# A change to a kernel

A Trainium2 kernel in raw Bass. Each change is traced through the code before it is run; then its result is given, and at the end why.

## The inputs

From the reference program:

~~~python
kernel_name = 'mk_conv_preact_d2_conv_nhwc768_r4_aff2fd'
~~~

The reference program's inputs, by name, type and shape:

~~~text
x: float32 [1, 16, 16, 192]
L0_conv_wq: float32 [192, 192]
L0_conv_bq: float32 [192]
L0_conv_wk: float32 [192, 192]
L0_conv_bk: float32 [192]
L0_conv_wv: float32 [192, 192]
L0_conv_bv: float32 [192]
L0_conv_wo: float32 [192, 192]
L0_conv_bo: float32 [192]
L0_conv_rel_pos_h: float32 [31, 16]
L0_conv_rel_pos_w: float32 [31, 16]
L1_conv_W_qkv: float32 [576, 192]
L1_conv_b_qkv: float32 [576]
L1_conv_A_q: float32 [4, 192]
L1_conv_B_q: float32 [192, 4]
L1_conv_A_v: float32 [4, 192]
L1_conv_B_v: float32 [192, 4]
L1_conv_rel_h: float32 [31, 16]
L1_conv_rel_w: float32 [31, 16]
L1_conv_W_proj: float32 [192, 192]
L1_conv_b_proj: float32 [192]
~~~

## The kernel

This version passes the check below.

~~~python
from contextlib import ExitStack
import concourse.bass as bass
from concourse import mybir
F32 = mybir.dt.float32
F32R = mybir.dt.float32r
ALU = mybir.AluOpType
ACT = mybir.ActivationFunctionType
AX = mybir.AxisListType
LAYERS = 2
P = 128
HW = 16
T = HW * HW
TT = T // P
C = 192
CH = 96
NC = C // CH
NH = 12
D = C // NH
G4 = 4
NG = NH // G4
PAIRS = NH // 2
GROUP = C // 32
R = 2 * HW - 1
RANK = 4
EPS = 1e-5
SCALE = [float(D) ** 0.5, float(D) ** -0.5]
LORA_SCALE = 1.0 / RANK
VW = 32
def attention_layers(nc, x, w_in0, w_out0, w_in1, w_out1, lora, rel, out):
    ctx = ExitStack()
    with ctx:
        def sb(name, shape, dt=F32):
            return ctx.enter_context(nc.sbuf_tensor(name, shape, dt))
        def sem(name):
            return ctx.enter_context(nc.semaphore(name))
        ident = sb("ident", [P, P])
        ident_r = sb("ident_r", [P, P], F32R)
        busy = sb("busy", [P, P], mybir.dt.bfloat16)
        gavg = sb("gavg", [CH, CH])
        gdev = sb("gdev", [CH, CH])
        warm = sb("warm", [1, 1])
        pow_exp = sb("pow_exp", [CH, NC])
        onehot = sb("onehot", [P, HW, HW])
        head_mask = sb("head_mask", [P, G4])
        pick_q = sb("pick_q", [P, G4, 64], F32R)
        pick_k = sb("pick_k", [P, G4, 64], F32R)
        pick_rh = sb("pick_rh", [P, G4, 64], F32R)
        pick_rl = sb("pick_rl", [P, G4, 64], F32R)
        ones4_raw = sb("ones4_raw", [4, 2, P])
        ones4 = sb("ones4", [4, 2, P], F32R)
        win = [sb(f"win{l}", [CH + 1, NC, 3 * C]) for l in range(LAYERS)]
        wout = [sb(f"wout{l}", [P, 2, C]) for l in range(LAYERS)]
        lora_ab = sb("lora_ab", [RANK, 4, C])
        rel_raw = sb("rel_raw", [P, LAYERS, 2 * R])
        rel_hi = sb("rel_hi", [P, LAYERS, 2 * R], F32R)
        rel_lo = sb("rel_lo", [P, LAYERS, 2 * R], F32R)
        table = [sb(f"table{l}", [P, 2, 2, R, G4], F32R) for l in range(LAYERS)]
        xt = [sb(f"xt{l}", [CH, NC, T]) for l in range(LAYERS)]
        stats = sb("stats", [CH, LAYERS, NC, 6])
        mv = sb("mv", [CH, LAYERS, NC, 2])
        gmean = sb("gmean", [CH, LAYERS, NC])
        ev = sb("ev", [CH, LAYERS, NC])
        vare = sb("vare", [CH, LAYERS, NC])
        rstd = sb("rstd", [CH, LAYERS, NC])
        xn = sb("xn", [CH + 1, NC, T])
        zq = sb("zq", [P, NG, T], F32R)
        zk = sb("zk", [P, NG, T], F32R)
        va = sb("va", [P, TT, NH, VW])
        rr_hi = sb("rr_hi", [P, NG, T], F32R)
        rr_lo = sb("rr_lo", [P, NG, T], F32R)
        qs = sb("qs", [P, NH, T], F32R)
        ks = sb("ks", [P, NH, T], F32R)
        nm = sb("nm", [P, PAIRS, 2, TT])
        nmhl = sb("nmhl", [P, PAIRS, TT, 2, 2], F32R)
        nmt = sb("nmt", [4, PAIRS, T], F32R)
        pt = sb("pt", [P, PAIRS, 2, TT, T])
        ot = sb("ot", [P, NG, T])
        rinv = sb("rinv", [P, NG, TT, G4])
        on = sb("on", [P, TT, C])
        ont = sb("ont", [P, 2, T])
        res = sb("res", [P, TT, C])
        ps = ctx.enter_context(nc.psum_tensor("ps", [P, 8, 512], F32))
        ld_x, ld_rel, ld_lora, stored = (sem(n) for n in ("ld_x", "ld_rel", "ld_lora", "stored"))
        ld_win = [sem(f"ld_win{l}") for l in range(LAYERS)]
        ld_wout = [sem(f"ld_wout{l}") for l in range(LAYERS)]
        zeroed, made_ident, made_gavg, made_ones4, made_ones, made_va = (sem(n) for n in (
            "zeroed", "made_ident", "made_gavg", "made_ones4", "made_ones", "made_va"))
        made_gdev, made_mask, made_pick = (sem(n) for n in ("made_gdev", "made_mask", "made_pick"))
        pick_zero, made_keys, made_ident_r, made_busy = (sem(n) for n in (
            "pick_zero", "made_keys", "made_ident_r", "made_busy"))
        (gn_ps, qk_ps, v_ps, rel_ps, k_ps, q_ps, r_ps, s_ps, st_ps, nmt_ps, o_ps, oq_ps, ont_ps,
         y_ps, lora_ps) = (sem(n) for n in (
            "gn_ps", "qk_ps", "v_ps", "rel_ps", "k_ps", "q_ps", "r_ps", "s_ps", "st_ps", "nmt_ps",
            "o_ps", "oq_ps", "ont_ps", "y_ps", "lora_ps"))
        (warmed, xt_sb, relhi_sb, z_hi, rr_hi_sb, moved_act, nmt_sb, p_sb, ont_sb,
         ot_act, res_act) = (sem(n) for n in (
            "warmed", "xt_sb", "relhi_sb", "z_hi", "rr_hi_sb", "moved_act", "nmt_sb", "p_sb",
            "ont_sb", "ot_act", "res_act"))
        (rello_sb, tab_sb, bn, var_sb, ev_sb, mean_sb, xn_sb, z_lo, v_sb, rr_lo_sb, moved_dve,
         max_sb, nm_hi, nm_lo, ot_sb, ri_sb, on_sb, wl_sb, res_dve) = (sem(n) for n in (
            "rello_sb", "tab_sb", "bn", "var_sb", "ev_sb", "mean_sb", "xn_sb", "z_lo", "v_sb",
            "rr_lo_sb", "moved_dve", "max_sb", "nm_hi", "nm_lo", "ot_sb", "ri_sb", "on_sb",
            "wl_sb", "res_dve"))
        rstd_sb = sem("rstd_sb")
        X_BANK = [3, 4]
        GN_BANK, VAR_BANK = 6, [7, 2]
        V_BANK = [3, 0]
        REL_BANK = 4
        K_BANK, Q_BANK, R_BANK = [0, 1, 2], [3, 5, 2], [4, 6, 7]
        S_BANK = [0, 1]
        ST_BANK = [3, 5]
        O_BANK, NM_BANK = [2, 2, 1], 7
        ONT_BANK = [7, 2]
        Y_BANK = 3
        LORA_BANK = [0, 7]
        ACT_MOVES = [("k", 0, 0), ("k", 1, 0), ("k", 1, 1), ("k", 2, 0), ("k", 2, 1),
                     ("q", 0, 0), ("r", 0, 0), ("q", 1, 0), ("q", 1, 1), ("r", 1, 0), ("r", 1, 1),
                     ("r", 2, 0), ("r", 2, 1), ("q", 2, 0), ("q", 2, 1)]
        DVE_MOVES = [("k", 0, 1), ("q", 0, 1), ("r", 0, 1)]
        BUSY_WITH_MAXIMA = [8, 5]
        BUSY_AT_START = 33
        BUSY_BEFORE_MEANS, BUSY_BEFORE_VARIANCE, BUSY_BEFORE_QK = [0, 5], [8, 9], [17, 14]
        ON_ROWS = [P, C - P]
        out_tokens = out.rearrange("b h w c -> (b h w) c").rearrange("(t p) c -> p t c", p=P)
        block = ctx.enter_context(nc.Block())
        @block.sync
        def _(sp):
            sp.dma_start(xt[0][:, :, :], x.rearrange("(k p) t -> p k t", p=CH)).then_inc(ld_x, 16)
            for l, (w_in, w_out) in enumerate(((w_in0, w_out0), (w_in1, w_out1))):
                for ic in range(NC):
                    sp.dma_start(win[l][0:CH, ic, :], w_in[ic * CH:(ic + 1) * CH, :]).then_inc(ld_win[l], 16)
                sp.dma_start(win[l][CH:CH + 1, 0, :], w_in[C:C + 1, :]).then_inc(ld_win[l], 16)
                if l == 0:
                    sp.dma_start(rel_raw[:, :, :], rel).then_inc(ld_rel, 16)
                    sp.dma_start(lora_ab[:, :, :], lora).then_inc(ld_lora, 16)
                sp.dma_start(wout[l][:, 0, :], w_out[0:P, :]).then_inc(ld_wout[l], 16)
                sp.dma_start(wout[l][0:C - P, 1, :], w_out[P:C, :]).then_inc(ld_wout[l], 16)
                sp.dma_start(wout[l][C - P:C - P + 1, 1, :], w_out[C:C + 1, :]).then_inc(ld_wout[l], 16)
            sp.wait_ge(res_act, 1)
            sp.wait_ge(res_dve, 1)
            sp.dma_start(out_tokens, res[:, :, :]).then_inc(stored, 16)
            sp.wait_ge(stored, 16)
        def rel_src(which, half):
            v = ps[0:64, REL_BANK + 2 * which + half, 0:8 * NG * HW]
            if which == 0:
                return v.rearrange("p (h g w) -> p g h w", g=NG, w=HW)
            return v.rearrange("p (w g h) -> p g h w", g=NG, h=HW)
        def rel_dst(tile, which, half):
            v = tile[64 * which:64 * which + 64, :, :].rearrange("p g (h w) -> p g h w", w=HW)
            return v[:, :, 8 * half:8 * half + 8, :] if which == 0 else v[:, :, :, 8 * half:8 * half + 8]
        def chunk_rows(which, g):
            m = 64 * (g + NG * which)
            return ps[m % P:m % P + 64, m // P, 0:T]
        def move_args(l, move):
            kind, g, odd = move
            bank, tile, r, done = {"k": (K_BANK, ks, 0, k_ps), "q": (Q_BANK, qs, 0, q_ps),
                                   "r": (R_BANK, qs, 64, r_ps)}[kind]
            return (tile[r:r + 64, G4 * g + odd:G4 * g + odd + 3:2, :],
                    ps[64 * odd:64 * odd + 64, bank[g], :].rearrange("p (u t) -> p u t", t=T),
                    done, NG * l + g + 1)
        @block.gpsimd
        def _(pool):
            def inverse_deviation(l):
                pool.wait_ge(var_sb, l + 1)
                pool.tensor_tensor(rstd[:, l, :], vare[:, l, :], pow_exp[:, :],
                                   ALU.pow).then_inc(rstd_sb, 1)
            pool.memset(ident[:, :], 0.0).then_inc(zeroed, 1)
            pool.wait_ge(zeroed, 1)
            pool.affine_select(out=ident[:, :], in_=ident[:, :], compare_op=ALU.not_equal, fill=1.0,
                               base=0, pattern=[[-1, P]], channel_multiplier=1).then_inc(made_ident, 1)
            pool.memset(gavg[:, :], 1.0 / GROUP).then_inc(zeroed, 1)
            pool.wait_ge(zeroed, 2)
            gv = gavg[:, :].rearrange("p (g k) -> p g k", k=GROUP)
            pool.affine_select(out=gv, in_=gv, compare_op=ALU.is_ge, fill=0.0, base=0,
                               pattern=[[-GROUP, CH // GROUP], [0, GROUP]],
                               channel_multiplier=1).then_inc(zeroed, 1)
            pool.wait_ge(zeroed, 3)
            pool.affine_select(out=gv, in_=gv, compare_op=ALU.is_ge, fill=0.0, base=GROUP - 1,
                               pattern=[[GROUP, CH // GROUP], [0, GROUP]],
                               channel_multiplier=-1).then_inc(made_gavg, 1)
            pool.memset(pow_exp[:, :], -0.5).then_inc(zeroed, 1)
            pool.memset(onehot[:, :, :], 0.0).then_inc(zeroed, 1)
            for n, steps in enumerate(([-1, 0], [0, -1], [-1, 0], [0, -1])):
                pool.wait_ge(zeroed, 5 + n)
                pool.affine_select(out=onehot[:, :, :], in_=onehot[:, :, :], compare_op=ALU.not_equal,
                                   fill=1.0, base=-(64 + D * n), pattern=[[s_, HW] for s_ in steps],
                                   channel_multiplier=1).then_inc(zeroed, 1)
            inverse_deviation(0)
            pool.memset(va[:, :, :, D:VW], 0.0).then_inc(zeroed, 1)
            pool.memset(ones4_raw[:, :, :], 1.0).then_inc(zeroed, 1)
            pool.wait_ge(zeroed, 11)
            pool.memset(va[:, :, :, D:D + 1], 1.0).then_inc(made_va, 1)
            pool.affine_select(out=ones4_raw[:, :, :], in_=ones4_raw[:, :, :],
                               compare_op=ALU.is_ge, fill=0.0, base=0, pattern=[[-2, 2], [0, P]],
                               channel_multiplier=1).then_inc(zeroed, 1)
            pool.wait_ge(zeroed, 12)
            pool.affine_select(out=ones4[:, :, :], in_=ones4_raw[:, :, :],
                               compare_op=ALU.is_ge, fill=0.0, base=1, pattern=[[2, 2], [0, P]],
                               channel_multiplier=-1).then_inc(made_ones4, 1)
            inverse_deviation(1)
        @block.scalar
        def _(act):
            def copy(dst, src, scale=1.0):
                return act.activation(dst, src, ACT.Copy, scale=scale)
            def layer_input():
                for ic in range(NC):
                    act.wait_ge(bn, 4 + ic + 1)
                    copy(xt[1][:, ic, :], ps[0:CH, X_BANK[ic], 0:T]).then_inc(xt_sb, 1)
            act.activation(warm[:, :], nc.const_aps.scalar_like(0.0, warm[:, :]), ACT.Exp).then_inc(warmed, 1)
            act.wait_ge(made_ident, 1)
            by_head = ident[:, :].rearrange("p (s j c) -> p j s c", s=2, j=G4)
            by_pos = ident[:, :].rearrange("p (k j) -> p j k", j=G4)
            copy(ident_r[:, :], ident[:, :]).then_inc(made_ident_r, 1)
            for n in range(2):
                copy(pick_k[:, :, :].rearrange("p j (s r c) -> p r j s c", s=2, r=2)[:, n],
                     by_head).then_inc(made_pick, 1)
            act.wait_ge(ld_rel, 16)
            for l in range(LAYERS):
                copy(rel_hi[:, l, :], rel_raw[:, l, :], scale=1.0 / SCALE[l]).then_inc(relhi_sb, 1)
            for n in range(2):
                copy(pick_q[:, :, :].rearrange("p j (r s c) -> p r j s c", s=2, r=2)[:, n],
                     by_head).then_inc(made_pick, 1)
            copy(pick_rh[:, :, 0:32], by_pos).then_inc(made_pick, 1)
            copy(pick_rl[:, :, 32:64], by_pos).then_inc(made_pick, 1)
            def key_onehots(n):
                act.wait_ge(zeroed, 9)
                copy(ks[64:P, 3 * n:3 * n + 3, :], onehot[64:P, :, :].rearrange("p a b -> p (a b)")
                     .unsqueeze(1).to_broadcast([64, 3, T])).then_inc(made_keys, 1)
            def move(l, n):
                dst, src, done, count = move_args(l, ACT_MOVES[n])
                act.wait_ge(done, count)
                copy(dst, src).then_inc(moved_act, 1)
            def max_rows(l, p):
                act.wait_ge(nmt_ps, PAIRS * l + p + 1)
                copy(nmt[:, p, :], ps[0:4, NM_BANK, 0:T]).then_inc(nmt_sb, 1)
            def probabilities(l, p):
                act.wait_ge(st_ps, PAIRS * l + p + 1)
                act.activation(pt[:, p, :, :, :].rearrange("p a k t -> p a (k t)"),
                               ps[:, ST_BANK[p % 2]:ST_BANK[p % 2] + 2, :], ACT.Exp,
                               scale=SCALE[l]).then_inc(p_sb, 1)
            for l in range(LAYERS):
                if l == 0:
                    for n in range(3):
                        key_onehots(n)
                else:
                    layer_input()
                for which in range(2):
                    for g in range(NG):
                        act.wait_ge(qk_ps, 3 * l + (64 * (g + NG * which)) // P + 1)
                        copy((zq, zk)[which][0:64, g, :], chunk_rows(which, g)).then_inc(z_hi, 1)
                    if l == 0 and which == 1:
                        key_onehots(3)
                for which in range(2):
                    for half in range(2):
                        act.wait_ge(rel_ps, 4 * l + 2 * which + half + 1)
                        copy(rel_dst(rr_hi, which, half), rel_src(which, half)).then_inc(rr_hi_sb, 1)
                    if which == 0:
                        for n in range(3):
                            move(l, n)
                for n in range(3, 13):
                    move(l, n)
                max_rows(l, 0)
                for n in range(13, 15):
                    move(l, n)
                for p in range(PAIRS):
                    probabilities(l, p)
                    if p == 0:
                        max_rows(l, 1)
                    if p + 2 < PAIRS:
                        max_rows(l, p + 2)
                for n, r0 in ((2, 0), (3, 64)):
                    act.wait_ge(o_ps, 4 * l + n + 1)
                    copy(ot[r0:r0 + 64, 2, :], ps[r0:r0 + 64, O_BANK[2], 0:T]).then_inc(ot_act, 1)
                for kc in range(2):
                    act.wait_ge(ont_ps, 2 * l + kc + 1)
                    copy(ont[0:ON_ROWS[kc], kc, :],
                         ps[0:ON_ROWS[kc], ONT_BANK[kc], 0:T]).then_inc(ont_sb, 1)
            act.wait_ge(y_ps, NC + 1)
            copy(res[:, 0, :], ps[:, Y_BANK, 0:C]).then_inc(res_act, 1)
        @block.vector
        def _(dve):
            dve.memset(busy[:, :], 0.0).then_inc(made_busy, 1)
            dve.memset(xn[CH:CH + 1, 0, :], 1.0).then_inc(made_ones, 1)
            dve.memset(ont[C - P:C - P + 1, 1, :], 1.0).then_inc(made_ones, 1)
            dve.memset(pick_rh[:, :, 32:64].bitcast(F32), 0.0).then_inc(pick_zero, 1)
            dve.memset(pick_rl[:, :, 0:32].bitcast(F32), 0.0).then_inc(pick_zero, 1)
            dve.wait_ge(made_ident, 1)
            dve.tensor_reduce(head_mask[:, :], ident[:, :].rearrange("p (s j c) -> p j s c", s=2, j=G4),
                              AX.XY, ALU.add).then_inc(made_mask, 1)
            dve.wait_ge(made_gavg, 1)
            dve.tensor_tensor(gdev[:, :], ident[0:CH, 0:CH], gavg[:, :], ALU.subtract).then_inc(made_gdev, 1)
            def move(l, n):
                dst, src, done, count = move_args(l, DVE_MOVES[n])
                dve.wait_ge(done, count)
                dve.tensor_copy(dst, src).then_inc(moved_dve, 1)
            def normalise(l, g):
                dve.wait_ge(oq_ps, NG * l + g + 1)
                q = ps[:, O_BANK[g], T:2 * T].rearrange("p (t j d) -> p t j d", t=TT, j=G4)
                dve.reciprocal(rinv[:, g, :, :], q[:, :, :, D]).then_inc(ri_sb, 1)
                dve.wait_ge(ri_sb, NG * l + g + 1)
                dve.tensor_tensor(
                    on[:, :, 64 * g:64 * g + 64].rearrange("p t (j d) -> p t j d", d=D), q[:, :, :, 0:D],
                    rinv[:, g, :, :].unsqueeze(3).to_broadcast([P, TT, G4, D]), ALU.mult).then_inc(on_sb, 1)
            def maxima(l, p):
                for a in range(2):
                    dve.wait_ge(s_ps, NH * l + 2 * p + a + 1)
                    dve.tensor_reduce(nm[:, p, a, :], ps[:, S_BANK[a], :].rearrange("p (t k) -> p t k", k=T),
                                      AX.X, ALU.max, negate=True).then_inc(max_sb, 1)
                by_tile = nm[:, p, :, :].rearrange("p a t -> p t a")
                dve.wait_ge(max_sb, NH * l + 2 * p + 2)
                dve.tensor_copy(nmhl[:, p, :, :, 0], by_tile).then_inc(nm_hi, 1)
                dve.wait_ge(nm_hi, PAIRS * l + p + 1)
                dve.tensor_tensor(nmhl[:, p, :, :, 1], by_tile, nmhl[:, p, :, :, 0].bitcast(F32),
                                  ALU.subtract).then_inc(nm_lo, 1)
            def out_columns(l, g):
                dve.wait_ge(o_ps, 4 * l + g + 1)
                dve.tensor_copy(ot[:, g, :], ps[:, O_BANK[g], 0:T]).then_inc(ot_sb, 1)
            def values(l, t):
                dve.wait_ge(v_ps, TT * l + t + 1)
                dve.tensor_copy(va[:, t, :, 0:D], ps[:, V_BANK[t], 0:C].rearrange("p (h d) -> p h d", d=D)
                                ).then_inc(v_sb, 1)
            def lora(s):
                dve.wait_ge(ld_win[1], 48)
                dve.wait_ge(lora_ps, s + 1)
                cols = win[1][0:CH, :, 2 * s * C:(2 * s + 1) * C]
                dve.scalar_tensor_tensor(
                    out=cols, in0=ps[0:CH, LORA_BANK[s], 0:2 * C].rearrange("p (k n) -> p k n", k=NC),
                    scalar=LORA_SCALE, in1=cols, op0=ALU.mult, op1=ALU.add).then_inc(wl_sb, 1)
            for l in range(LAYERS):
                for ic in range(NC):
                    if l == 0:
                        dve.wait_ge(ld_x, 16)
                        source = xt[0][:, ic, :]
                    else:
                        dve.wait_ge(y_ps, ic + 1)
                        source = ps[0:CH, X_BANK[ic], 0:T]
                    dve.bn_stats(stats[:, l, ic, :], source).then_inc(bn, 1)
                for ic in range(NC):
                    dve.wait_ge(bn, 4 * l + ic + 1)
                    dve.bn_aggr(mv[:, l, ic, :], stats[:, l, ic, :]).then_inc(bn, 1)
                dve.wait_ge(bn, 4 * l + 4)
                dve.wait_ge(gn_ps, 2 * l + 1)
                for ic in range(NC):
                    dev = ps[0:CH, GN_BANK, 2 + ic:3 + ic]
                    dve.scalar_tensor_tensor(out=ev[:, l, ic:ic + 1], in0=dev, scalar=dev,
                                             in1=mv[:, l, ic, 1:2],
                                             op0=ALU.mult, op1=ALU.add).then_inc(ev_sb, 1)
                dve.tensor_copy(gmean[:, l, :], ps[0:CH, GN_BANK, 0:2]).then_inc(mean_sb, 1)
                dve.wait_ge(gn_ps, 2 * l + 2)
                dve.tensor_scalar(vare[:, l, :], ps[0:CH, VAR_BANK[l], 0:2], EPS, None,
                                  ALU.add).then_inc(var_sb, 1)
                dve.wait_ge(mean_sb, l + 1)
                if l == 1:
                    lora(0)
                    dve.wait_ge(xt_sb, NC)
                dve.wait_ge(rstd_sb, l + 1)
                for ic in range(NC):
                    dve.tensor_scalar(xn[0:CH, ic, :], xt[l][:, ic, :], gmean[:, l, ic:ic + 1],
                                      rstd[:, l, ic:ic + 1], ALU.subtract, ALU.mult).then_inc(xn_sb, 1)
                if l == 1:
                    lora(1)
                if l == 0:
                    dve.wait_ge(relhi_sb, LAYERS)
                    for k in range(LAYERS):
                        dve.scalar_tensor_tensor(out=rel_lo[:, k, :], in0=rel_raw[:, k, :],
                                                 scalar=1.0 / SCALE[k], in1=rel_hi[:, k, :].bitcast(F32),
                                                 op0=ALU.mult, op1=ALU.subtract).then_inc(rello_sb, 1)
                    dve.wait_ge(made_mask, 1)
                    for k in range(LAYERS):
                        dve.wait_ge(rello_sb, k + 1)
                        for part, half in enumerate((rel_hi, rel_lo)):
                            dve.tensor_tensor(
                                table[k][:, part, :, :, :].rearrange("p s r j -> p (s r) j"),
                                half[:, k, :].bitcast(F32).unsqueeze(2).to_broadcast([P, 2 * R, G4]),
                                head_mask[:, :].unsqueeze(1).to_broadcast([P, 2 * R, G4]),
                                ALU.mult).then_inc(tab_sb, 1)
                for which in range(2):
                    for g in range(NG):
                        z = (zq, zk)[which]
                        dve.wait_ge(z_hi, 6 * l + NG * which + g + 1)
                        dve.tensor_tensor(z[64:P, g, :], chunk_rows(which, g), z[0:64, g, :].bitcast(F32),
                                          ALU.subtract).then_inc(z_lo, 1)
                values(l, 0)
                for which in range(2):
                    for half in range(2):
                        n = 4 * l + 2 * which + half + 1
                        dve.wait_ge(rr_hi_sb, n)
                        dve.tensor_tensor(rel_dst(rr_lo, which, half), rel_src(which, half),
                                          rel_dst(rr_hi, which, half).bitcast(F32),
                                          ALU.subtract).then_inc(rr_lo_sb, 1)
                    if which == 0:
                        move(l, 0)
                move(l, 1)
                values(l, 1)
                move(l, 2)
                for p in range(PAIRS):
                    maxima(l, p)
                out_columns(l, 0)
                normalise(l, 0)
                out_columns(l, 1)
                normalise(l, 1)
                normalise(l, 2)
            dve.wait_ge(y_ps, NC + 2)
            dve.tensor_copy(res[:, 1, :], ps[:, Y_BANK + 1, 0:C]).then_inc(res_dve, 1)
        @block.tensor
        def _(pe):
            mm = pe.matmul
            def keep_busy(n, bank=5):
                for _ in range(n):
                    mm(ps[:, bank, 0:P], busy[:, :], busy[:, :], start=True, stop=True)
            pe.wait_ge(made_busy, 1)
            keep_busy(BUSY_AT_START)
            def group_means(l):
                pe.wait_ge(bn, 4 * l + 4)
                pe.wait_ge(made_gavg, 1)
                pe.wait_ge(made_gdev, 1)
                mm(ps[0:CH, GN_BANK, 0:2], gavg[:, :], mv[:, l, :, 0], start=True, stop=True)
                mm(ps[0:CH, GN_BANK, 2:4], gdev[:, :], mv[:, l, :, 0], start=True,
                   stop=True).then_inc(gn_ps, 1)
            def group_variance(l):
                pe.wait_ge(ev_sb, 2 * l + 2)
                mm(ps[0:CH, VAR_BANK[l], 0:2], gavg[:, :], ev[:, l, :], start=True,
                   stop=True).then_inc(gn_ps, 1)
            def moved(l, *moves):
                for engine_moves, signal in ((ACT_MOVES, moved_act), (DVE_MOVES, moved_dve)):
                    last = max((engine_moves.index(m) + 1 for m in moves if m in engine_moves), default=0)
                    if last:
                        pe.wait_ge(signal, len(engine_moves) * l + last)
            def both(kind, g):
                return (kind, g, 0), (kind, g, 1)
            def key_rows(l, g):
                if g == 0:
                    pe.wait_ge(made_pick, 2)
                    pe.wait_ge(z_lo, 6 * l + 6)
                for u in range(2):
                    last = mm(ps[:, K_BANK[g], u * T:(u + 1) * T],
                              pick_k[:, 2 * u:2 * u + 2, :].rearrange("p j n -> p (j n)"), zk[:, g, :],
                              start=True, stop=True)
                last.then_inc(k_ps, 1)
            def query_rows(l, g):
                if g == 0:
                    pe.wait_ge(made_pick, 6)
                    pe.wait_ge(v_sb, TT * l + 1)
                elif g == 1:
                    pe.wait_ge(rr_lo_sb, 4 * l + 4)
                else:
                    moved(l, *both("k", 2))
                for u in range(2):
                    last = mm(ps[:, Q_BANK[g], u * T:(u + 1) * T],
                              pick_q[:, 2 * u:2 * u + 2, :].rearrange("p j n -> p (j n)"), zq[:, g, :],
                              start=True, stop=True)
                last.then_inc(q_ps, 1)
            def relative_rows(l, g):
                pe.wait_ge(pick_zero, 2)
                if g > 0:
                    pe.wait_ge(rr_lo_sb, 4 * l + 4)
                else:
                    pe.wait_ge(rr_lo_sb, 4 * l + 1)
                for part, (pick, rr, split) in enumerate(((pick_rh, rr_hi, rr_hi_sb), (pick_rl, rr_lo, rr_lo_sb))):
                    pe.wait_ge(split, 4 * l + 4)
                    for u in range(2):
                        last = mm(ps[:, R_BANK[g], u * T:(u + 1) * T],
                                  pick[:, 2 * u:2 * u + 2, :].rearrange("p j n -> p (j n)"), rr[:, g, :],
                                  start=(part == 0 and u == 0), stop=(part == 1), skip_group_check=True)
                last.then_inc(r_ps, 1)
            def scores(l, p, heads=(0, 1)):
                if p == 0 and 0 in heads:
                    pe.wait_ge(made_keys, 4)
                    moved(l, *(m for g in range(NG) for m in both("k", g)))
                    pe.wait_ge(v_sb, TT * l + 2)
                moved(l, *both("q", p // 2), *both("r", p // 2))
                for a in heads:
                    if p >= 1:
                        pe.wait_ge(max_sb, NH * l + 2 * p + a - 1)
                    for t in range(TT):
                        last = mm(ps[:, S_BANK[a], t * T:(t + 1) * T],
                                  qs[:, 2 * p + a, t * P:(t + 1) * P], ks[:, 2 * p + a, :],
                                  start=True, stop=True)
                    last.then_inc(s_ps, 1)
            def scores_t(l, p):
                if p == 0:
                    moved(l, *both("q", 0), *both("r", 0))
                elif p == 1:
                    moved(l, *both("q", 1), *both("r", 1))
                else:
                    pe.wait_ge(p_sb, PAIRS * l + p - 1)
                for a in range(2):
                    for t in range(TT):
                        mm(ps[:, ST_BANK[p % 2] + a, t * T:(t + 1) * T],
                           ks[:, 2 * p + a, t * P:(t + 1) * P], qs[:, 2 * p + a, :],
                           start=(t == 0), stop=False, skip_group_check=True)
            def turn_max(l, p):
                if p == 0:
                    pe.wait_ge(made_ident_r, 1)
                    moved(l, *both("r", 2))
                else:
                    pe.wait_ge(nmt_sb, PAIRS * l + p)
                pe.wait_ge(nm_lo, PAIRS * l + p + 1)
                for t in range(TT):
                    last = mm(ps[0:4, NM_BANK, t * P:(t + 1) * P],
                              nmhl[:, p, t, :, :].rearrange("p a s -> p (a s)"), ident_r[:, :],
                              start=True, stop=True)
                last.then_inc(nmt_ps, 1)
            def add_max(l, p):
                if l == 0 and p == 0:
                    pe.wait_ge(made_ones4, 1)
                pe.wait_ge(nmt_sb, PAIRS * l + p + 1)
                for a in range(2):
                    for t in range(TT):
                        last = mm(ps[:, ST_BANK[p % 2] + a, t * T:(t + 1) * T], ones4[:, a, :], nmt[:, p, :],
                                  start=False, stop=True, skip_group_check=True)
                last.then_inc(st_ps, 1)
            def probs_v(l, n):
                g, heads = ((0, (0, 1, 2, 3)), (1, (0, 1, 2, 3)), (2, (0, 1)), (2, (2, 3)))[n]
                if n == 0:
                    moved(l, *both("q", 2))
                    pe.wait_ge(v_sb, TT * l + 2)
                    pe.wait_ge(made_va, 1)
                elif n == 1:
                    pe.wait_ge(on_sb, NG * l + 1)
                elif n == 2:
                    pe.wait_ge(max_sb, NH * l + NH)
                pe.wait_ge(p_sb, PAIRS * l + (2, 4, 5, 6)[n])
                for t in range(TT):
                    for j in heads:
                        last = mm(ps[32 * j:32 * j + 32, O_BANK[g], 0:T], va[:, t, G4 * g + j, :],
                                  pt[:, 2 * g + j // 2, j % 2, t, :], start=(t == 0), stop=(t == TT - 1))
                last.then_inc(o_ps, 1)
            def turn_out(l, g):
                if g < 2:
                    pe.wait_ge(ot_sb, 2 * l + g + 1)
                else:
                    pe.wait_ge(ot_act, 2 * l + 2)
                for t in range(TT):
                    last = pe.transpose(ps[:, O_BANK[g], T + t * P:T + (t + 1) * P],
                                        ot[:, g, t * P:(t + 1) * P], ident[:, :])
                last.then_inc(oq_ps, 1)
            def turn_on(l, kc):
                pe.wait_ge(on_sb, NG * l + 2 + kc)
                for t in range(TT):
                    last = pe.transpose(ps[0:ON_ROWS[kc], ONT_BANK[kc], t * P:(t + 1) * P],
                                        on[:, t, kc * P:kc * P + ON_ROWS[kc]], ident[:, :])
                last.then_inc(ont_ps, 1)
            def residual(l, m):
                pe.wait_ge(p_sb, PAIRS * l + PAIRS - 1)
                if l == 0:
                    mm(ps[0:CH, Y_BANK + m, 0:T], ident[0:CH, 0:CH], xt[0][:, m, :], start=True,
                       stop=False, skip_group_check=True)
                else:
                    pe.wait_ge(xt_sb, NC)
                    for ic in range(NC):
                        mm(ps[:, Y_BANK + m, ic * CH:(ic + 1) * CH], xt[1][:, ic, m * P:(m + 1) * P],
                           ident[0:CH, 0:CH], start=(ic == 0), stop=False, is_transpose=True,
                           skip_group_check=True)
            def output_product(l, kc, m):
                k = ON_ROWS[kc] + kc
                if l == 0:
                    return mm(ps[0:CH, Y_BANK + m, 0:T], wout[0][0:k, kc, m * CH:(m + 1) * CH],
                              ont[0:k, kc, :], start=False, stop=(kc == 1), skip_group_check=True)
                return mm(ps[:, Y_BANK + m, 0:C], ont[0:k, kc, m * P:(m + 1) * P],
                          wout[1][0:k, kc, :], start=False, stop=(kc == 1), skip_group_check=True)
            def lora_columns(s):
                pe.wait_ge(ld_lora, 16)
                for ic in range(NC):
                    last = mm(ps[0:CH, LORA_BANK[s], ic * C:(ic + 1) * C],
                              lora_ab[:, s, ic * CH:(ic + 1) * CH], lora_ab[:, 2 + s, :],
                              start=True, stop=True)
                last.then_inc(lora_ps, 1)
            def values(l, t):
                if t == 1:
                    moved(l, *both("k", 0))
                for ic in range(NC):
                    rows = CH + 1 - ic
                    last = mm(ps[:, V_BANK[t], 0:C], xn[0:rows, ic, t * P:(t + 1) * P],
                              win[l][0:rows, ic, 2 * C:3 * C], start=(ic == 0), stop=(ic == 1))
                last.then_inc(v_ps, 1)
            for l in range(LAYERS):
                if l == 1:
                    lora_columns(0)
                keep_busy(BUSY_BEFORE_MEANS[l])
                group_means(l)
                keep_busy(BUSY_BEFORE_VARIANCE[l])
                group_variance(l)
                if l == 1:
                    lora_columns(1)
                keep_busy(BUSY_BEFORE_QK[l])
                pe.wait_ge(xn_sb, 2 * l + 1)
                pe.wait_ge(made_ones, 2)
                pe.wait_ge(ld_win[l], 48)
                if l == 1:
                    pe.wait_ge(wl_sb, 1)
                for ic, m in ((0, 0), (0, 1), (1, 0), (1, 1), (0, 2), (1, 2)):
                    if (ic, m) == (1, 0):
                        pe.wait_ge(xn_sb, 2 * l + 2)
                    rows = CH + 1 - ic
                    last = mm(ps[:, m, 0:T], win[l][0:rows, ic, m * P:(m + 1) * P], xn[0:rows, ic, :],
                              start=(ic == 0), stop=(ic == 1))
                    if ic == 1:
                        last.then_inc(qk_ps, 1)
                if l == 1:
                    pe.wait_ge(wl_sb, 2)
                values(l, 0)
                if l == 0:
                    pe.wait_ge(tab_sb, 4)
                pe.wait_ge(z_lo, 6 * l + NG)
                for which in range(2):
                    for i in range(HW):
                        if which == 0:
                            moving = zq[:, :, i * HW:(i + 1) * HW]
                        else:
                            moving = zq[:, :, :].rearrange("p g (h w) -> p g h w", w=HW)[:, :, :, i]
                        b, c = REL_BANK + 2 * which + i // 8, (i % 8) * NG * HW
                        for part in range(2):
                            last = mm(ps[0:64, b, c:c + NG * HW],
                                      table[l][:, part, which, HW - 1 - i:2 * HW - 1 - i, :].rearrange(
                                          "p r j -> p (r j)"), moving, start=(part == 0), stop=(part == 1))
                        if i % 8 == 7:
                            last.then_inc(rel_ps, 1)
                    if which == 0:
                        key_rows(l, 0)
                        key_rows(l, 1)
                key_rows(l, 2)
                query_rows(l, 0)
                values(l, 1)
                relative_rows(l, 0)
                query_rows(l, 1)
                relative_rows(l, 1)
                relative_rows(l, 2)
                query_rows(l, 2)
                scores(l, 0)
                scores_t(l, 0)
                scores(l, 1)
                scores_t(l, 1)
                turn_max(l, 0)
                scores(l, 2)
                add_max(l, 0)
                turn_max(l, 1)
                moved(l, *both("q", 2))
                keep_busy(BUSY_WITH_MAXIMA[0], bank=O_BANK[0])
                for p in range(PAIRS):
                    if 0 < p and p + 1 < PAIRS:
                        scores_t(l, p + 1)
                    if p + 3 < PAIRS:
                        scores(l, p + 3)
                    if p == 0:
                        keep_busy(BUSY_WITH_MAXIMA[1], bank=O_BANK[0])
                    if p + 2 < PAIRS:
                        turn_max(l, p + 2)
                    if p + 1 < PAIRS:
                        add_max(l, p + 1)
                    if p in (2, 4):
                        probs_v(l, p // 2 - 1)
                    if p == 5:
                        probs_v(l, 2)
                    if p in (3, 5):
                        turn_out(l, (p - 3) // 2)
                probs_v(l, 3)
                residual(l, 0)
                turn_out(l, 2)
                turn_on(l, 0)
                residual(l, 1)
                turn_on(l, 1)
                pe.wait_ge(ld_wout[l], 48)
                pe.wait_ge(ont_sb, 2 * l + 1)
                for m in range(2):
                    output_product(l, 0, m)
                pe.wait_ge(ont_sb, 2 * l + 2)
                for m in range(2):
                    output_product(l, 1, m).then_inc(y_ps, 1)
def kernel(**inputs):
    import numpy as _np
    import concourse.bacc as _bacc
    from concourse import mybir as _mybir
    from concourse.bass_utils import run_bass_kernel_spmd as _run
    nc = _bacc.Bacc("TRN2", target_bir_lowering=False, num_devices=1)
    w = {name: _np.asarray(a) for name, a in inputs.items()}
    def with_bias(row, weights, bias):
        return _np.insert(weights, row, bias, axis=0)
    def columns(rel):
        return _np.tile(rel[::-1].T, (P // D, 1))
    packed = {
        "x": w["x"].reshape(T, C).T,
        "w_in0": with_bias(C, _np.concatenate([w[f"L0_conv_w{n}"] for n in "qkv"], axis=1),
                           _np.concatenate([w[f"L0_conv_b{n}"] for n in "qkv"])),
        "w_out0": with_bias(C, w["L0_conv_wo"], w["L0_conv_bo"]),
        "w_in1": with_bias(C, w["L1_conv_W_qkv"].T, w["L1_conv_b_qkv"]),
        "w_out1": with_bias(C, w["L1_conv_W_proj"].T, w["L1_conv_b_proj"]),
        "lora": _np.stack([w["L1_conv_A_q"], w["L1_conv_A_v"], w["L1_conv_B_q"].T, w["L1_conv_B_v"].T], axis=1),
        "rel": _np.concatenate([columns(w[n]) for n in ("L0_conv_rel_pos_h", "L0_conv_rel_pos_w",
                                                        "L1_conv_rel_h", "L1_conv_rel_w")], axis=1)
        .reshape(P, LAYERS, 2 * R),
    }
    arrays, args = {}, []
    for name, a in packed.items():
        a = _np.ascontiguousarray(a)
        arrays[f"in_{name}_dram"] = a
        args.append(nc.dram_tensor(f"in_{name}_dram", a.shape, _mybir.dt.from_np(a.dtype), kind="ExternalInput").ap())
    args.append(nc.dram_tensor("out_0_dram", (1, HW, HW, C), F32, kind="ExternalOutput").ap())
    attention_layers(nc, *args)
    r = _run(nc, [arrays], core_ids=[0])
    return r.results[0]["out_0_dram"]
~~~

## The check

Each version is built for the chip and then run in the instruction-level simulator with its race detector on. The run must end, and the outputs must be finite and agree with the reference within bounds. A version can fail by a data race, a semaphore race, a deadlock, NaN or inf, wrong values, a read of memory that it has not written, or a refusal by the build. The simulator fills memory that was never written with NaN and refuses most reads of bytes that still belong to an earlier tile. The race detector takes semaphore waits and drains, with what follows from them, as order. Queue order serves between TensorE's matmuls and transposes, except in the row-tile case below; on another engine it does not order a compute instruction's write after an earlier compute instruction's read, whatever the distance. It also counts as data races, when nothing orders them, two engines on one PSUM bank and 32-partition quadrant, reads included; two matmuls from different row tiles of one tiling mode into one bank and quadrant; and two Pool instructions in which different Q7 cores both read or both write the same 16 partitions, the cores being counted from each operand's start partition. A wait on an engine's compute instruction covers its earlier compute instructions. Most reads of SBUF or PSUM bytes last written under another tensor's name are refused, padding included.

## Change 1, to the kernel above

~~~diff
--- before.py
+++ after.py
@@ -46,8 +46,8 @@
         pick_k = sb("pick_k", [P, G4, 64], F32R)
         pick_rh = sb("pick_rh", [P, G4, 64], F32R)
         pick_rl = sb("pick_rl", [P, G4, 64], F32R)
-        ones4_raw = sb("ones4_raw", [4, 2, P])
-        ones4 = sb("ones4", [4, 2, P], F32R)
+        ones4_raw = sb("ones4_raw", [P, 2, P])
+        ones4 = sb("ones4", [P, 2, P], F32R)
         win = [sb(f"win{l}", [CH + 1, NC, 3 * C]) for l in range(LAYERS)]
         wout = [sb(f"wout{l}", [P, 2, C]) for l in range(LAYERS)]
         lora_ab = sb("lora_ab", [RANK, 4, C])
@@ -72,7 +72,7 @@
         ks = sb("ks", [P, NH, T], F32R)
         nm = sb("nm", [P, PAIRS, 2, TT])
         nmhl = sb("nmhl", [P, PAIRS, TT, 2, 2], F32R)
-        nmt = sb("nmt", [4, PAIRS, T], F32R)
+        nmt = sb("nmt", [P, PAIRS, T], F32R)
         pt = sb("pt", [P, PAIRS, 2, TT, T])
         ot = sb("ot", [P, NG, T])
         rinv = sb("rinv", [P, NG, TT, G4])
@@ -102,6 +102,7 @@
             "rr_lo_sb", "moved_dve", "max_sb", "nm_hi", "nm_lo", "ot_sb", "ri_sb", "on_sb",
             "wl_sb", "res_dve"))
         rstd_sb = sem("rstd_sb")
+        nmt_zero = sem("nmt_zero")
         X_BANK = [3, 4]
         GN_BANK, VAR_BANK = 6, [7, 2]
         V_BANK = [3, 0]
@@ -231,8 +232,10 @@
                 act.wait_ge(done, count)
                 copy(dst, src).then_inc(moved_act, 1)
             def max_rows(l, p):
+                if l == 0 and p == 0:
+                    act.wait_ge(nmt_zero, 1)
                 act.wait_ge(nmt_ps, PAIRS * l + p + 1)
-                copy(nmt[:, p, :], ps[0:4, NM_BANK, 0:T]).then_inc(nmt_sb, 1)
+                copy(nmt[0:4, p, :], ps[0:4, NM_BANK, 0:T]).then_inc(nmt_sb, 1)
             def probabilities(l, p):
                 act.wait_ge(st_ps, PAIRS * l + p + 1)
                 act.activation(pt[:, p, :, :, :].rearrange("p a k t -> p a (k t)"),
@@ -268,9 +271,8 @@
                         max_rows(l, 1)
                     if p + 2 < PAIRS:
                         max_rows(l, p + 2)
-                for n, r0 in ((2, 0), (3, 64)):
-                    act.wait_ge(o_ps, 4 * l + n + 1)
-                    copy(ot[r0:r0 + 64, 2, :], ps[r0:r0 + 64, O_BANK[2], 0:T]).then_inc(ot_act, 1)
+                act.wait_ge(o_ps, NG * l + 3)
+                copy(ot[:, 2, :], ps[:, O_BANK[2], 0:T]).then_inc(ot_act, 1)
                 for kc in range(2):
                     act.wait_ge(ont_ps, 2 * l + kc + 1)
                     copy(ont[0:ON_ROWS[kc], kc, :],
@@ -284,6 +286,7 @@
             dve.memset(ont[C - P:C - P + 1, 1, :], 1.0).then_inc(made_ones, 1)
             dve.memset(pick_rh[:, :, 32:64].bitcast(F32), 0.0).then_inc(pick_zero, 1)
             dve.memset(pick_rl[:, :, 0:32].bitcast(F32), 0.0).then_inc(pick_zero, 1)
+            dve.memset(nmt[:, :, :].bitcast(F32), 0.0).then_inc(nmt_zero, 1)
             dve.wait_ge(made_ident, 1)
             dve.tensor_reduce(head_mask[:, :], ident[:, :].rearrange("p (s j c) -> p j s c", s=2, j=G4),
                               AX.XY, ALU.add).then_inc(made_mask, 1)
@@ -313,7 +316,7 @@
                 dve.tensor_tensor(nmhl[:, p, :, :, 1], by_tile, nmhl[:, p, :, :, 0].bitcast(F32),
                                   ALU.subtract).then_inc(nm_lo, 1)
             def out_columns(l, g):
-                dve.wait_ge(o_ps, 4 * l + g + 1)
+                dve.wait_ge(o_ps, NG * l + g + 1)
                 dve.tensor_copy(ot[:, g, :], ps[:, O_BANK[g], 0:T]).then_inc(ot_sb, 1)
             def values(l, t):
                 dve.wait_ge(v_ps, TT * l + t + 1)
@@ -506,23 +509,22 @@
                     pe.wait_ge(made_ones4, 1)
                 pe.wait_ge(nmt_sb, PAIRS * l + p + 1)
                 for a in range(2):
-                    for t in range(TT):
-                        last = mm(ps[:, ST_BANK[p % 2] + a, t * T:(t + 1) * T], ones4[:, a, :], nmt[:, p, :],
-                                  start=False, stop=True, skip_group_check=True)
+                    last = mm(ps[:, ST_BANK[p % 2] + a, :].rearrange("k (t q) -> k t q", q=T), ones4[:, a, :],
+                              nmt[:, p, :].unsqueeze(1).to_broadcast([P, TT, T]),
+                              start=False, stop=True, skip_group_check=True)
                 last.then_inc(st_ps, 1)
-            def probs_v(l, n):
-                g, heads = ((0, (0, 1, 2, 3)), (1, (0, 1, 2, 3)), (2, (0, 1)), (2, (2, 3)))[n]
-                if n == 0:
+            def probs_v(l, g):
+                if g == 0:
                     moved(l, *both("q", 2))
                     pe.wait_ge(v_sb, TT * l + 2)
                     pe.wait_ge(made_va, 1)
-                elif n == 1:
+                elif g == 1:
                     pe.wait_ge(on_sb, NG * l + 1)
-                elif n == 2:
+                else:
                     pe.wait_ge(max_sb, NH * l + NH)
-                pe.wait_ge(p_sb, PAIRS * l + (2, 4, 5, 6)[n])
+                pe.wait_ge(p_sb, PAIRS * l + 2 * g + 2)
                 for t in range(TT):
-                    for j in heads:
+                    for j in range(G4):
                         last = mm(ps[32 * j:32 * j + 32, O_BANK[g], 0:T], va[:, t, G4 * g + j, :],
                                   pt[:, 2 * g + j // 2, j % 2, t, :], start=(t == 0), stop=(t == TT - 1))
                 last.then_inc(o_ps, 1)
@@ -530,7 +532,7 @@
                 if g < 2:
                     pe.wait_ge(ot_sb, 2 * l + g + 1)
                 else:
-                    pe.wait_ge(ot_act, 2 * l + 2)
+                    pe.wait_ge(ot_act, l + 1)
                 for t in range(TT):
                     last = pe.transpose(ps[:, O_BANK[g], T + t * P:T + (t + 1) * P],
                                         ot[:, g, t * P:(t + 1) * P], ident[:, :])
@@ -650,11 +652,9 @@
                         add_max(l, p + 1)
                     if p in (2, 4):
                         probs_v(l, p // 2 - 1)
-                    if p == 5:
-                        probs_v(l, 2)
                     if p in (3, 5):
                         turn_out(l, (p - 3) // 2)
-                probs_v(l, 3)
+                probs_v(l, 2)
                 residual(l, 0)
                 turn_out(l, 2)
                 turn_on(l, 0)
~~~

### Trace

1. Hunks in order.
 - `ones4_raw` and `ones4` grow from 4 partitions to P.
 - `nmt` grows from 4 partitions to P.
 - A semaphore `nmt_zero` is added.
 - `max_rows` waits on it at layer 0, pair 0, and writes `nmt[0:4, p, :]`.
 - ACT's two half copies of `ot[..., 2, :]` become one 128-row copy, with one wait on `o_ps` and one `ot_act` increment.
 - DVE gains a memset of `nmt`.
 - `out_columns` counts `o_ps` by NG per layer.
 - `add_max` makes one 512-column matmul per `a`, with K=128 and a broadcast moving operand.
 - `probs_v` is indexed by group, three calls per layer.
 - `turn_out` for g=2 waits for `ot_act` at l+1.
 - The call at p==5 disappears and `probs_v(l, 2)` follows the loop.

2. Space. `ones4_raw` and `ones4` take 2·128·4 = 1024 bytes per partition each, and `nmt` takes 6·256·4 = 6144. The free size is unchanged, and a tensor with few partitions already reserves its bytes on all 128, so nothing grows. One more semaphore joins a set below the 256 on the core, of which some are reserved.

3. Do the new rows of `ones4` hold the right mask? `pool.memset(ones4_raw[:, :, :], 1.0)` now fills 128 rows. The first select keeps channel − 2a ≥ 0, and the second keeps 1 − channel + 2a ≥ 0. For a=0, channels 0 and 1 keep 1.0; for a=1, channels 2 and 3 do. Channels 4 to 127 fail the second test in both cases and become 0.0. Every row is written, so no NaN is left.

4. Are the Pool steps still ordered? Counts on `zeroed` are: ident 1, gavg 2, select 3, pow_exp 4, onehot 5, its four selects 6 to 9, va 10, ones4_raw 11. `pool.wait_ge(zeroed, 11)` comes before the first select, which makes 12, and `wait_ge(zeroed, 12)` comes before the second. All these operands start at partition 0, so each core meets its own 16 partitions. The `va` memset of column D stands behind the wait for 11, which covers the wider `va` memset. Ordered.

5. Who writes rows 4 to 127 of `nmt` before PE reads them? Only `dve.memset(nmt[:, :, :].bitcast(F32), 0.0).then_inc(nmt_zero, 1)`, over the whole tensor. ACT's first `max_rows(0, 0)` has `act.wait_ge(nmt_zero, 1)` ahead of its copy, and the copy increments `nmt_sb`. PE's `pe.wait_ge(nmt_sb, PAIRS * l + p + 1)` therefore follows the memset through ACT. Later ACT copies come after that wait on the same queue, so the overlapping write of rows 0 to 3 is ordered as well.

6. Can this memset block anything? It stands before `dve.wait_ge(made_ident, 1)`, needs nothing itself, and only delays DVE. It has no input, so the two-input quadrant hang cannot apply. Writing zeros through an F32 view of an F32R tensor is also what `pick_rh[:, :, 32:64].bitcast(F32)` receives before a matmul reads it; zero is exact in either type.

7. Is the new matmul legal and of the right shape? Stationary: `ones4[:, a, :]`, 128×128 F32R. Moving: `nmt[:, p, :].unsqueeze(1).to_broadcast([P, TT, T])`, which is 128 by 2 by 256 with step 0 in the middle. The partition dim still steps one row. Output: 128 by 2 by 256 fp32, 2048 bytes, exactly one bank. The Trainium skill's TensorE page gives 512 moving columns as the maximum for every dtype, so this sits at the limit and not beyond it. Both operands are F32R.

8. Does it accumulate correctly? `scores_t` writes t=0 with `start=True`, clearing the bank's bits and setting those of columns 0 to 255. At t=1, with `start=False`, columns 256 to 511 find clear bits, overwrite and set them. `add_max` has `start=False` over all 512, so every column adds. Column (t, q) receives the sum over channels 2a and 2a+1 of `nmt[c, p, q]`, the high and low halves, as the two former matmuls gave. Channels 4 to 127 add 0·0. The increment on the a=1 matmul follows a=0 in PE's order.

9. Rewriting `nmt` in layer 1: ACT's copy follows `nmt_ps` ≥ 7 and more. Those PE increments come after layer 0's `add_max` reads in PE order, so the reads are covered.

10. The `o_ps` counts. PE increments at p=2 (g=0), p=4 (g=1) and after the loop (g=2): 1, 2, 3 in layer 0 and 4, 5, 6 in layer 1. DVE waits for 3l+1 and 3l+2; ACT waits for 3l+3, hence 3 and 6. `ot_act` is 1 after layer 0 and 2 after layer 1, and PE waits for l+1. All agree, and no use of 4·l is left on `o_ps`.

11. Does the later `probs_v(l, 2)` leave a cycle? Take layer 0. At p=5 PE now meets `turn_out(0, 1)`, waiting for `ot_sb` 2. DVE's `out_columns(0, 1)` needs `o_ps` 2, incremented at p=4, and its preceding `normalise(0, 0)` needs `oq_ps` 1, issued at p=3. Neither needs g=2. Then `probs_v` waits for `max_sb` 12 and `p_sb` 6. The maxima precede `out_columns(0, 0)` on DVE, and `add_max(0, 5)` is issued at p=4, so ACT reaches `probabilities(0, 5)`. ACT then waits for `o_ps` 3. No cycle.

12. Bank 1. The g=2 products write columns 0 to 255 in four quadrants, after DVE's last maxima read through `max_sb` 12. Each quadrant has its own start at t=0, and VW=32 rows fill it, so ACT's 128-row copy reads only written data. While ACT reads, PE goes to `residual(l, 0)` on bank 3, whose earlier reader is covered by `p_sb` 6l+5, and then stops at `ot_act`. DVE's `normalise(l, 1)` is on bank 2, and its g=2 read of bank 1 waits for `oq_ps` 3l+3, after ACT's copy. Could the split copies have guarded another access? Their only consumer was `turn_out`, which now waits for the full copy.

13. Bank 2 after the reorder. `turn_out(l, 1)` writes after `ot_sb`, DVE reads after `oq_ps`, and PE returns with `turn_on(l, 1)` only after `on_sb` 3l+3. No overlap.

14. Weighing. No fault was found. The riskiest new access is PE's read of `nmt` rows 4 to 127, closed by `act.wait_ge(nmt_zero, 1)` ahead of the copy that PE waits for. What remains is some builder rule on the broadcast F32R operand. The forecast is a pass.

Verdict before the run: it passes the check (chance of passing: 90 in 100).

### Result

The version passed the check. It also gave the right result on a Trainium2 chip.

## Why change 1 passed

A near version failed with a data race:

~~~text
PsumBankConflict: PSUM bank conflict (core 0): Activation READ(ps) and the earlier DVE READ(ps) both use PSUM bank 1, partitions 0-31, and nothing orders them: the earlier instruction is DVE instruction #70 and engine Activation is only synchronized with DVE instructions through #67.
Prior Instruction I-433 : DVE TensorCopy wait:S[o_ps]>=3 out=[dt.float32@ot_set+640:[[768, 128], [1, 128]]] in=[dt.float32@ps_set+640:[[4096, 128], [1, 128]]]  update:S[ot_sb]++1
Current Instruction I-210 : ACT Activation wait:S[o_ps]>=3 out=[dt.float32@ot_set+512:[[768, 128], [1, 128]]] in=[dt.float32@ps_set+512:[[4096, 128], [1, 128]], 0, 1, 0] func=ActivationFunctionType.Copy  update:S[ot_act]++1
~~~

From that version to this one:

~~~diff
--- before.py
+++ after.py
@@ -273,5 +273,5 @@
                         max_rows(l, p + 2)
                 act.wait_ge(o_ps, NG * l + 3)
-                copy(ot[:, 2, 0:P], ps[:, O_BANK[2], 0:P]).then_inc(ot_act, 1)
+                copy(ot[:, 2, :], ps[:, O_BANK[2], 0:T]).then_inc(ot_act, 1)
                 for kc in range(2):
                     act.wait_ge(ont_ps, 2 * l + kc + 1)
@@ -317,7 +317,6 @@
                                   ALU.subtract).then_inc(nm_lo, 1)
             def out_columns(l, g):
-                t0 = P if g == 2 else 0
                 dve.wait_ge(o_ps, NG * l + g + 1)
-                dve.tensor_copy(ot[:, g, t0:T], ps[:, O_BANK[g], t0:T]).then_inc(ot_sb, 1)
+                dve.tensor_copy(ot[:, g, :], ps[:, O_BANK[g], 0:T]).then_inc(ot_sb, 1)
             def values(l, t):
                 dve.wait_ge(v_ps, TT * l + t + 1)
@@ -404,5 +403,4 @@
                 out_columns(l, 1)
                 normalise(l, 1)
-                out_columns(l, 2)
                 normalise(l, 2)
             dve.wait_ge(y_ps, NC + 2)
@@ -532,6 +530,7 @@
                 last.then_inc(o_ps, 1)
             def turn_out(l, g):
-                pe.wait_ge(ot_sb, NG * l + g + 1)
-                if g == 2:
+                if g < 2:
+                    pe.wait_ge(ot_sb, 2 * l + g + 1)
+                else:
                     pe.wait_ge(ot_act, l + 1)
                 for t in range(TT):
~~~

The place most likely to break is bank 1, `O_BANK[2]`, after the last product. `copy(ot[:, 2, :], ps[:, O_BANK[2], 0:T]).then_inc(ot_act, 1)` makes ACT the only reader of the group-2 product, all 256 columns at once. DVE touches the bank next in `normalise(l, 2)`, behind `dve.wait_ge(oq_ps, NG * l + g + 1)`. That third increment comes from `turn_out(l, 2)`, which PE issues only after `pe.wait_ge(ot_act, l + 1)`. So DVE's read follows ACT's.

The near version split this copy by columns: ACT took `0:P`, and DVE took the rest through `out_columns(l, 2)`. The message names I-433 (DVE, `ps_set+640`) and I-210 (ACT, `ps_set+512`). Both wait only for `o_ps` 3, and neither waits for the other. Disjoint columns are no protection: the check's rule and the Trainium skill's PSUM page both go by bank and 32-partition quadrant, and both include reads against reads.

The widened maximum addition holds too. `act.wait_ge(nmt_zero, 1)` puts the memset before ACT's first copy, and PE's `nmt_sb` wait carries that order. The 512-column `add_max` fits one bank.

The trace in hindsight. Step 12 decided it for bank 1: ACT's whole copy, then `turn_out` behind `ot_act`, then DVE's read behind `oq_ps`, 3l+3. Steps 3 to 8 closed the enlarged mask and the broadcast matmul. The recounted values agree: `zeroed` 11 and 12, `o_ps` 3 and 6, `ot_act` 1 and 2, `p_sb` 6l+5. The doubt left in step 14, a builder rule on the broadcast F32R operand, is settled: the version was built and passed, and the chip gave the right result.

To carry over. When a change redistributes the copies out of one PSUM bank among engines, check that any two engines reading the same bank and quadrant are ordered by a semaphore, even when their columns are disjoint.
